# A change to a kernel

A Trainium2 kernel in raw Bass. Each change is traced through the code before it is run; then its result is given, and at the end why.

## The inputs

From the reference program:

~~~python
kernel_name = 'mk_adaln_d1_jaxref_r8_2db6c0'
_drawn_inputs = setup_inputs
def setup_inputs(seed: int=0):
    np.random.seed(seed)
    _w = jnp.asarray
    def _L0_attn_setup():
        import jax, jax.numpy as jnp
        import numpy as np
        BH = 32
        BW = 32
        key = jax.random.key(seed)
        k1, k2, k3, k4 = jax.random.split(key, 4)
        B, S, K, N = (2, 256, 512, 512)
        data = jax.random.normal(k1, (B, S, K), dtype=jnp.float32)
        weight = jax.random.normal(k2, (N, K), dtype=jnp.float32) * 0.02
        bias = jax.random.normal(k3, (N,), dtype=jnp.float32) * 0.02
        Nb, Kb = (N // BH, K // BW)
        block_on = jax.random.uniform(k4, (Nb, Kb)) < 0.3
        mask = jnp.repeat(jnp.repeat(block_on, BH, axis=0), BW, axis=1).astype(jnp.int32)
        return {'data': data, 'mask': mask, 'weight': weight, 'bias': bias}
    _L0_attn_in = _L0_attn_setup()
    def _L0_ffn_setup():
        import jax, jax.numpy as jnp
        import numpy as np
        DIM = 512
        HID = 1376
        R = 16
        SCALING = 32.0 / 16.0
        def _lora_linear(x, w, a, b):
            base = jnp.einsum('bsd,od->bso', x, w)
            low = jnp.einsum('bsr,or->bso', jnp.einsum('bsd,rd->bsr', x, a), b)
            return base + low * SCALING
        key = jax.random.key(seed)
        ks = jax.random.split(key, 10)
        s_in = 1.0 / np.sqrt(DIM)
        s_hid = 1.0 / np.sqrt(HID)
        return {'x': jax.random.normal(ks[0], (4, 256, DIM), jnp.float32), 'w1': jax.random.normal(ks[1], (HID, DIM), jnp.float32) * s_in, 'w3': jax.random.normal(ks[2], (HID, DIM), jnp.float32) * s_in, 'w2': jax.random.normal(ks[3], (DIM, HID), jnp.float32) * s_hid, 'lora_A1': jax.random.normal(ks[4], (R, DIM), jnp.float32) * s_in, 'lora_B1': jax.random.normal(ks[5], (HID, R), jnp.float32) * 0.02, 'lora_A3': jax.random.normal(ks[6], (R, DIM), jnp.float32) * s_in, 'lora_B3': jax.random.normal(ks[7], (HID, R), jnp.float32) * 0.02, 'lora_A2': jax.random.normal(ks[8], (R, HID), jnp.float32) * s_hid, 'lora_B2': jax.random.normal(ks[9], (DIM, R), jnp.float32) * 0.02}
    _L0_ffn_in = _L0_ffn_setup()
    _L0_c = _w((lambda *s: np.random.randn(*s).astype(np.float32) * 0.05)(2, 512))
    _L0_wmod = _w((lambda *s: np.random.randn(*s).astype(np.float32) * 0.05)(512, 6 * 512) * 512 ** (-0.5))
    _d = {'L0_attn_data': _L0_attn_in['data'], 'L0_attn_mask': _L0_attn_in['mask'], 'L0_attn_weight': _L0_attn_in['weight'], 'L0_attn_bias': _L0_attn_in['bias'], 'L0_ffn_w1': _L0_ffn_in['w1'], 'L0_ffn_w3': _L0_ffn_in['w3'], 'L0_ffn_w2': _L0_ffn_in['w2'], 'L0_ffn_lora_A1': _L0_ffn_in['lora_A1'], 'L0_ffn_lora_B1': _L0_ffn_in['lora_B1'], 'L0_ffn_lora_A3': _L0_ffn_in['lora_A3'], 'L0_ffn_lora_B3': _L0_ffn_in['lora_B3'], 'L0_ffn_lora_A2': _L0_ffn_in['lora_A2'], 'L0_ffn_lora_B2': _L0_ffn_in['lora_B2'], 'L0_c': _L0_c, 'L0_wmod': _L0_wmod}
    _x0 = _d['L0_attn_data']
    _d['L0_attn_data'] = jax.random.normal(jax.random.fold_in(jax.random.key(seed), 1), (2, 512, 512), dtype=_x0.dtype)
    del _x0
    return _d
def setup_inputs(seed=0):
    import zlib
    import numpy as np
    out = dict(_drawn_inputs(seed))
    spreads = {}
    factors = {'L0_attn_bias': 8.0}
    for name, (base, spread) in spreads.items():
        noise = np.random.default_rng([zlib.crc32(name.encode()), seed]).standard_normal(out[name].shape)
        drawn = base * np.exp(spread * noise) if base else spread * noise
        out[name] = jnp.asarray(drawn.astype(out[name].dtype))
    for name, factor in factors.items():
        out[name] = (out[name] * factor).astype(out[name].dtype)
    return out
~~~

## The kernel

This version passes the check below. Parts that the changes do not touch are left out, as marked.

~~~python
from contextlib import ExitStack
import numpy as np
import concourse.bass as bass
from concourse import mybir
P = 128
ALU = mybir.AluOpType
ACT = mybir.ActivationFunctionType
AX = mybir.AxisListType
F32 = mybir.dt.float32
F32R = mybir.dt.float32r
I32 = mybir.dt.int32
B, S, D, HID, R = 2, 512, 512, 1376, 16
# ... lines 13 to 16 left out
KT = D // P
T = S // P
TILES = B * T
NORMS = 2 * TILES
HT = -(-HID // P)
WIDTH = [min(P, HID - j * P) for j in range(HT)]
NB = D // BLOCK
HALF = D // 2
# ... lines 25 to 27 left out
QUAD = 32
SHIFT_A, SCALE_A, GATE_A, SHIFT_F, SCALE_F, GATE_F = range(6)
A2_COLS = -(-HT // 2) * P
# ... lines 31 to 38 left out
LORA_RAW = sum(hi - lo for lo, hi in LORA_CUTS[0:LORA_EARLY])
ROWS = 6
SELECT, UV_SELECT = 0, KT
KEEP_B = UV_SELECT + 2 * QUAD
KEEP_A, KEEP_UV, HALF_ON = KEEP_B + 1, KEEP_B + 2, KEEP_B + 3
CONST_COLS = HALF_ON + 2
# ... lines 45 to 50 stand in the diff
FIRST_MERGES = 2
def side_jobs():
# ... lines 53 to 59 stand in the diff
            jobs.append(("turn", STEP_TURN[s]))
    return jobs
SIDE_JOBS = side_jobs()
SIDE = {job: n for n, job in enumerate(SIDE_JOBS)}
def build(nc, x, x_cols, mask, weight, bias, ffn, lora, c, wmod_ca, wmod_sa, wmod, identity, blocks, consts, out):
    x_rows = x.rearrange("(b p t) d -> b p t d", b=B, p=P)
    out_rows = out.rearrange("b (p t) d -> b p t d", p=P)
    wmod_rows = wmod.rearrange("(k p) n -> p k n", p=P)
    with ExitStack() as ctx:
        def sb(name, shape, dt=F32, at=ctx):
            return at.enter_context(nc.sbuf_tensor(name, shape, dt))
        def sem(name):
            return ctx.enter_context(nc.semaphore(name))
        xt = sb("xt", [P, B, T, D])
        ht_hi = [sb(f"ht_hi{b}", [P, KT, S], F32R) for b in range(B)]
        ht_lo = [sb(f"ht_lo{b}", [P, KT, S], F32R) for b in range(B)]
# ... lines 76 to 84 left out
        shift = sb("shift", [P, KT, B])
        one_plus = sb("one_plus", [P, KT, B])
        stats = sb("stats", [P, 2, 6])
        moments = sb("moments", [P, NORMS, 2])
# ... lines 89 to 91 left out
        def weight_tiles(js, at):
            for j in js:
                up_hi.append(sb(f"w13_hi{j}", [P, KT, 2, WIDTH[j]], F32R, at))
                up_lo.append(sb(f"w13_lo{j}", [P, KT, 2, WIDTH[j]], F32R, at))
                down_hi.append(sb(f"w2_hi{j}", [P, D], F32R, at))
                down_lo.append(sb(f"w2_lo{j}", [P, D], F32R, at))
        up_hi, up_lo, down_hi, down_lo = [], [], [], []
        weight_tiles(range(1), ctx)
        with ExitStack() as early:
# ... lines 101 to 121 left out
            hbuf = sb("hbuf", [P, 2, S], at=early)
# ... lines 123 to 125 left out
        weight_tiles(range(1, HT), ctx)
        bias_sb = gate_row
        mid = [wa[:, t] for t in range(T)] + [work[:, t] for t in range(T)]
        gate_row_a = [mask_sb[:, b].bitcast(F32) for b in range(B)]
        acc = [ctx.enter_context(nc.psum_tensor(f"acc{t}", [P, D], F32)) for t in range(T)]
        up_a = ctx.enter_context(nc.psum_tensor("up_a", [P, S], F32))
        up_b = ctx.enter_context(nc.psum_tensor("up_b", [P, S], F32))
# ... lines 133 to 174 left out
        sa_ready = sem("sa_ready")
# ... lines 176 to 179 left out
        uv_ready = sem("uv_ready")
# ... lines 181 to 184 left out
        norm_rows_ready = sem("norm_rows_ready")
# ... lines 186 to 192 left out
        gates_ready = sem("gates_ready")
        gate_spread = sem("gate_spread")
        gate_copied = sem("gate_copied")
        gate_row_loaded = [[sem(f"gate_row_loaded{n}_{b}") for b in range(B)] for n in range(2)]
        stats_ready = sem("stats_ready")
        moments_ready = sem("moments_ready")
        exponent_ready = sem("exponent_ready")
        variance_ready = sem("variance_ready")
        rstd_ready = sem("rstd_ready")
        normed = sem("normed")
        turned = sem("turned")
        h_ready = sem("h_ready")
        high_ready = sem("high_ready")
        low_by_pool = sem("low_by_pool")
        low_by_dve = sem("low_by_dve")
        attn_out = sem("attn_out")
        attn_gated = sem("attn_gated")
        x1_by_pool = sem("x1_by_pool")
        x1_by_dve = sem("x1_by_dve")
# ... lines 212 to 216 left out
        h1_out = sem("h1_out")
        silu_ready = sem("silu_ready")
        h3_out = sem("h3_out")
        g_ready = sem("g_ready")
# ... lines 221 to 233 left out
        def weight_parts(r):
            j, n = divmod(r, 3)
            if n < 2:
                half = slice(n * KT // 2, (n + 1) * KT // 2)
                src = raw[:, r % SLOTS, 0:KT * WIDTH[j]].rearrange("p (k m n) -> p k m n", k=KT // 2, m=2)
                return src, up_hi[j][:, half], up_lo[j][:, half]
            return raw[0:WIDTH[j], r % SLOTS], down_hi[j][0:WIDTH[j]], down_lo[j][0:WIDTH[j]]
        def lora_place(n):
            start = sum(hi - lo for lo, hi in LORA_CUTS[n // LORA_EARLY * LORA_EARLY:n])
            return lora_raw[:, start:start + LORA_CUTS[n][1] - LORA_CUTS[n][0]]
        def turn_bank(q):
            return (up_a, up_b, side[0], side[1])[q]
        def merge_bank(r):
            return (up_b, up_a)[r] if r < FIRST_MERGES else side[SIDE[("merge", r)] % 2]
        def x1_done(i):
            by_pool = sum(m in X1_POOL for m in range(i + 1))
            return (x1_by_pool, by_pool) if i in X1_POOL else (x1_by_dve, i + 1 - by_pool)
        def x2_done(n):
            by_pool = sum(m in X2_POOL for m in range(n + 1))
            return (x2_by_pool, by_pool) if n in X2_POOL else (x2_by_dve, n + 1 - by_pool)
        def gate_bank(n):
            return side[SIDE[("gate", 1)] % 2] if n else up_b
        def moments_bank(b):
            return side[SIDE[("moments", 1)] % 2] if b else up_b
        def load_gates(queue, n, b):
            dst = gate_row if n else gate_row_a[b]
            for q in range(KT):
                row = q * QUAD + b
                queue.dma_start(dst[:, q * P:(q + 1) * P],
# ... lines 263 to 266 left out
        def _(sp):
# ... lines 268 to 297 left out
            for r in range(3 * HT):
# ... lines 299 to 301 left out
                elif r == 4:
                    sp.wait_ge(gates_ready, 1)
# ... lines 304 to 311 left out
            for b in range(B):
                sp.wait_ge(*((down_gated, T) if b else (gates_ready, 2)))
# ... lines 314 to 319 left out
        def _(pool):
# ... lines 321 to 324 left out
            for n, power in enumerate((-0.5, 0.5)):
                nc.gpsimd.memset(exponent[:, n], power).then_inc(exponent_ready, 1)
            def root(n, count, deviation=False):
                pool.wait_ge(moments_ready, n + count)
                at = slice(n, n + count)
                nc.gpsimd.tensor_scalar(rstd[:, at], moments[:, at, 1], EPS, None, ALU.add
                                        ).then_inc(variance_ready, count)
                pool.wait_ge(variance_ready, n + count)
                if deviation:
                    nc.gpsimd.tensor_tensor(moments[:, at, 1], rstd[:, at], exponent[:, 1, 0:count], ALU.pow
# ... lines 335 to 338 left out
            def x_low(k):
                pool.wait_ge(x_high_ready[1], k + 1)
                nc.gpsimd.tensor_tensor(ht_lo[1][:, k], x_chunk(1, k), f32(ht_hi[1][:, k]), ALU.subtract
                                        ).then_inc(x_low_ready[1], 1)
            def low(t):
                pool.wait_ge(high_ready, KT + t + 1)
                src = work[:, t].rearrange("p (k s) -> p k s", k=KT)
                tile = (slice(None), slice(None), slice(t * P, (t + 1) * P))
                nc.gpsimd.tensor_tensor(ht_lo[1][tile], src, f32(ht_hi[1][tile]), ALU.subtract
                                        ).then_inc(low_by_pool, 1)
            def spread(j):
                w = WIDTH[j]
                pool.wait_ge(parts_ready, 1 if j < 2 else LORA_EARLY + 1)
                pool.wait_ge(half_on_ready, 1)
                if j:
                    pool.wait_ge(merge_out, 3 * (j - 1) + 2)
                for n in range(2):
                    nc.gpsimd.tensor_scalar(b13[:, n, 0:w],
                                            f32(parts[:, LORA_B13 + j * P:LORA_B13 + j * P + w]),
                                            half_on[:, n:n + 1], None, ALU.mult).then_inc(b13_ready, 1)
            def add_x1(i):
                pool.wait_ge(attn_gated, i + 1)
                t = ORDER[i]
                nc.gpsimd.tensor_tensor(xt[:, 0, t], mid[t], xt[:, 0, t], ALU.add).then_inc(x1_by_pool, 1)
            def add_x2(n):
                b, t = divmod(n, T)
                pool.wait_ge(down_gated, n + 1)
                nc.gpsimd.tensor_tensor(xt[:, b, t], work[:, t], xt[:, b, t], ALU.add).then_inc(x2_by_pool, 1)
# ... lines 367 to 369 left out
            for k in range(1, KT):
                x_low(k)
            for i in X1_POOL:
                add_x1(i)
# ... lines 374 to 381 stand in the diff
            root(3 * T, 2)
            spread(5)
            root(3 * T + 2, 2)
            spread(6)
            low(0)
            spread(7)
            low(1)
            spread(8)
            low(2)
            spread(9)
            low(3)
            spread(10)
# ... lines 394 to 397 left out
        def _(act):
# ... lines 399 to 408 left out
            def ca_evacuate(n):
# ... lines 410 to 413 left out
                nc.scalar.activation(mod_rows[0:rows, 0:P], up_b[0:rows, 0:P], ACT.Copy).then_inc(ca_rows_ready, 1)
            def sa_evacuate():
                act.wait_ge(sa_out, 1)
                act.wait_ge(ca_cols_out, 2)
                nc.scalar.activation(mod_rows[:, 0:P], up_b[:, 0:P], ACT.Copy).then_inc(sa_rows_ready, 1)
            def mod_evacuate():
                act.wait_ge(mod_out, 1)
                act.wait_ge(gates_ready, 1)
                nc.scalar.activation(mod_rows[:], up_b[:, 0:HALF], ACT.Copy).then_inc(mod_rows_ready, 1)
            def x_high(b, k):
                act.wait_ge(xc_loaded[b][k], 16)
                nc.scalar.activation(ht_hi[b][:, k], x_chunk(b, k), ACT.Copy).then_inc(x_high_ready[b], 1)
            def masked_weight_high(b, k):
                act.wait_ge(wa_masked, k + 1)
                act.wait_ge(ca_ready, 2 if k else 1)
                nc.scalar.activation(wa_hi[b][:, k], wa[:, k], ACT.Identity, scale=scale_col(b, k)
                                     ).then_inc(wa_high_ready[b], 1)
            def norm_rows_evacuate(b):
                act.wait_ge(norm_rows_out, b + 1)
                at = slice(b * QUAD, b * QUAD + ROWS)
                nc.scalar.activation(norm_rows[at], moments_bank(b)[at], ACT.Copy).then_inc(norm_rows_ready, 1)
            def uv_high():
                act.wait_ge(uv_selected, 1)
                nc.scalar.activation(uv_parts[:], up_a[0:2 * QUAD], ACT.Copy).then_inc(uv_high_ready, 1)
            def gate_abs(n):
                act.wait_ge(gate_out, n + 1)
                act.wait_ge(*((cols_out, 1) if n else (sa_cols_out, 1)))
                nc.scalar.activation(mod_rows[:, 0:P], gate_bank(n)[:, 0:P], ACT.Abs, scale=2.0
                                     ).then_inc(gate_abs_ready, 1)
            def high(q):
                act.wait_ge(turned, q + 1)
                act.wait_ge(cols_ready, 1)
                act.wait_ge(attn_out, T)
# ... lines 447 to 455 stand in the diff
                act.wait_ge(turned, KT + t + 1)
                act.wait_ge(cols_ready, 1)
                src = side[SIDE[("turn", t)] % 2]
                for k in range(KT):
                    last = nc.scalar.activation(
                        work[:, t, k * P:(k + 1) * P], src[:, k * P:(k + 1) * P], ACT.Identity,
                        bias=shift[:, k, 1:2], scale=one_plus[:, k, 1:2])
                last.then_inc(h_ready, 1)
                act.wait_ge(h_ready, KT + t + 1)
                act.wait_ge(attn_out, TILES)
                nc.scalar.activation(ht_hi[1][:, :, t * P:(t + 1) * P], work[:, t].rearrange("p (k s) -> p k s", k=KT),
                                     ACT.Copy).then_inc(high_ready, 1)
            def weight_high(r):
                act.wait_ge(merged, r + 1)
                src, dst, _ = weight_parts(r)
                nc.scalar.activation(dst, src, ACT.Copy).then_inc(w_high_ready, 1)
            def lora_high(n):
                lo, hi = LORA_CUTS[n]
                act.wait_ge(lora_loaded[n], 16)
                nc.scalar.activation(parts[:, lo:hi], lora_place(n), ACT.Copy).then_inc(parts_high_ready, 1)
# ... lines 476 to 488 left out
            masked_weight_high(1, 3)
            x_high(1, 0)
            sa_evacuate()
# ... lines 492 to 516 stand in the diff
            for s in range(B * HT):
                w = WIDTH[s % HT]
                more = s + 1 < HT
                act.wait_ge(h1_out, s + 1)
# ... lines 521 to 528 stand in the diff
                act.wait_ge(g_ready, s + 1)
                nc.scalar.activation(g_hi[s % 2][0:w], g[0:w], ACT.Copy).then_inc(g_high_ready, 1)
                if more:
# ... lines 532 to 537 stand in the diff
        def _(dve):
            nc.vector.memset(f32(g_hi[0][:]), 1.0).then_inc(warm_ready, 1)
            def moment(n, src):
                if n >= 2:
# ... lines 542 to 544 left out
                nc.vector.bn_aggr(moments[:, n], stats[:, n % 2]).then_inc(moments_ready, 1)
            def moment_a(b, t):
                dve.wait_ge(x_loaded[b][t], 16)
                moment(NORM_A[b] + t, xt[:, b, t])
            def norm(n, b, t):
                dve.wait_ge(rstd_ready, n + 1)
                nc.vector.tensor_scalar(work[:, t], xt[:, b, t], moments[:, n, 0:1], rstd[:, n:n + 1],
                                        ALU.subtract, ALU.mult).then_inc(normed, 1)
            def norm_parts(b):
                dve.wait_ge(deviation_ready, b + 1)
                at = slice(NORM_A[b], NORM_A[b] + T)
                dve.wait_ge(norm_cols_cleared, 1)
                cols = norm_cols[:, :, b * QUAD:b * QUAD + ROWS].rearrange("p t (v c) -> p t v c", v=2)
                nc.vector.tensor_copy(cols[:, :, :, 0:2], moments[:, at].unsqueeze(3).broadcast_to([P, T, 2, 2])
                                      ).then_inc(norm_high_ready, 1)
                dve.wait_ge(norm_high_ready, b + 1)
                nc.vector.tensor_tensor(cols[:, :, :, 2], moments[:, at], f32(cols[:, :, :, 0]), ALU.subtract
                                        ).then_inc(norm_cols_ready, 1)
            def low(q):
                dve.wait_ge(high_ready, q + 1)
# ... lines 565 to 570 stand in the diff
                                        ).then_inc(x_low_ready[0], 1)
            def columns_ca(n):
                dve.wait_ge(uv_cols_cleared, 1)
                dve.wait_ge(ca_cols_out, n + 1)
                src = up_b[:, 2 * P:3 * P].rearrange("p (k r) -> p k r", k=KT)[:, 1:KT, 0:B] if n else up_b[:, P:P + B]
                scales = uv_cols[:, :, 0:2 * B].rearrange("p k (b v) -> p k b v", v=2)[:, :, :, 0]
                nc.vector.tensor_scalar(scales[:, 1:KT] if n else scales[:, 0], src, 1.0, None, ALU.add
                                        ).then_inc(ca_ready, 1)
            def columns_sa():
                dve.wait_ge(sa_cols_out, 1)
                shifts = uv_cols[:, :, 0:2 * B].rearrange("p k (b v) -> p k b v", v=2)[:, :, :, 1]
                nc.vector.tensor_copy(shifts, up_b[:, P:2 * P].rearrange("p (k r) -> p k r", k=KT)[:, :, 0:B]
                                      ).then_inc(sa_ready, 1)
            def columns_f():
                dve.wait_ge(cols_out, 1)
                src = up_b[:, 0:HALF].rearrange("p (c v h b) -> p v h c b", c=2, v=2, h=2)
                nc.vector.tensor_copy(shift[:].rearrange("p (h c) b -> p h c b", h=2), src[:, 0, :, :, 0:B])
                nc.vector.tensor_scalar(one_plus[:].rearrange("p (h c) b -> p h c b", h=2), src[:, 1, :, :, 0:B],
                                        1.0, None, ALU.add).then_inc(cols_ready, 1)
            def mask_sum(k):
                dve.wait_ge(mask_loaded[k], 16)
                nc.vector.tensor_reduce(mask_part[:, k * NB:(k + 1) * NB],
                                        mask_sb[:, k].rearrange("p (n c) -> p n c", c=BLOCK),
                                        AX.X, ALU.add).then_inc(mask_summed, 1)
            def mask_weight(k):
                blocks = slice(k * NB, (k + 1) * NB)
                dve.wait_ge(mask_out, k + 1)
                nc.vector.tensor_scalar(block_on[:, blocks], up_a[:, blocks], 0.0, None, ALU.is_gt
# ... lines 599 to 602 left out
                nc.vector.tensor_tensor(tile, tile, block_on[:, blocks].unsqueeze(2).broadcast_to([P, NB, BLOCK]),
                                        ALU.mult).then_inc(wa_masked, 1)
            def masked_weight_low(b, k):
                dve.wait_ge(wa_high_ready[b], k + 1)
                nc.vector.scalar_tensor_tensor(wa_lo[b][:, k], wa[:, k], scale_col(b, k), f32(wa_hi[b][:, k]),
                                               ALU.mult, ALU.subtract).then_inc(wa_low_ready[b], 1)
            def uv_sum():
                dve.wait_ge(uv_out, 1)
                dve.wait_ge(bias_loaded, 16 * B)
                nc.vector.tensor_tensor(uv_rows[:], up_a[:], bias_sb[:], ALU.add).then_inc(uv_rows_ready, 1)
            def uv_split():
                dve.wait_ge(uv_high_ready, 1)
                dve.wait_ge(const_loaded, 16)
                nc.vector.scalar_tensor_tensor(uv_parts[:], f32(uv_parts[:]), const[0:2 * QUAD, KEEP_UV:KEEP_UV + 1],
                                               up_a[0:2 * QUAD], ALU.mult, ALU.add).then_inc(uv_ready, 1)
            def gates_of(n):
                dst = (gates_a, gates_f)[n]
                dve.wait_ge(gate_abs_ready, n + 1)
                nc.vector.tensor_scalar(dst[:], gate_bank(n)[:, 0:P], 0.0, -0.5, ALU.is_ge, ALU.add
                                        ).then_inc(gate_sign_ready, 1)
                dve.wait_ge(gate_sign_ready, n + 1)
                nc.vector.scalar_tensor_tensor(dst[:], mod_rows[:, 0:P], 2 * GATE_MIN, dst[:], ALU.max, ALU.mult
                                               ).then_inc(gates_ready, 1)
            def lora_part(n):
                lo, hi = LORA_CUTS[n]
                keep = KEEP_A if n in LORA_A else KEEP_B
                dve.wait_ge(parts_high_ready, n + 1)
                nc.vector.scalar_tensor_tensor(parts[:, lo:hi], f32(parts[:, lo:hi]), const[:, keep:keep + 1],
                                               lora_place(n), ALU.mult, ALU.add).then_inc(parts_ready, 1)
            def attn_gate(b, i):
                t = ORDER[i]
                dve.wait_ge(attn_out, b * T + i + 1)
                dve.wait_ge(rstd_ready, NORM_A[b] + T)
                if b:
                    dve.wait_ge(gate_row_loaded[0][b], 16 * KT)
                    dve.wait_ge(turned, KT)
                else:
                    dve.wait_ge(gate_copied, 1)
                n = NORM_A[b] + t
                nc.vector.scalar_tensor_tensor(mid[b * T + t], attn[b][t][:], rstd[:, n:n + 1], gate_row_a[b],
                                               ALU.mult, ALU.mult).then_inc(attn_gated, 1)
            def add_x1(b, i):
                t = ORDER[i]
                dve.wait_ge(attn_gated, b * T + i + 1)
                nc.vector.tensor_tensor(xt[:, b, t], mid[b * T + t], xt[:, b, t], ALU.add).then_inc(x1_by_dve, 1)
            def merge(r):
                src, _, _ = weight_parts(r)
                rows = WIDTH[r // 3] if r % 3 == 2 else P
                cols = D if r % 3 == 2 else KT * WIDTH[r // 3]
# ... lines 652 to 654 left out
                nc.vector.scalar_tensor_tensor(w, merge_bank(r)[0:rows, 0:cols], SCALING, w,
                                               ALU.mult, ALU.add).then_inc(merged, 1)
            def weight_low(r):
                src, high, low_part = weight_parts(r)
                dve.wait_ge(w_high_ready, r + 1)
                nc.vector.tensor_tensor(low_part, src, f32(high), ALU.subtract).then_inc(w_ready, 1)
            def down_end(n):
                b, t = divmod(n, T)
# ... lines 663 to 666 left out
                nc.vector.tensor_tensor(work[:, t], acc[t][:], gate_row[:], ALU.mult).then_inc(down_gated, 1)
# ... lines 668 to 670 left out
                nc.vector.tensor_tensor(xt[:, b, t], work[:, t], xt[:, b, t], ALU.add).then_inc(x2_by_dve, 1)
# ... lines 672 to 690 left out
            for t in range(T):
                moment_a(0, t)
            masked_weight_low(1, 1)
            norm_parts(0)
# ... lines 695 to 711 stand in the diff
                if i == 1:
                    columns_f()
            merge(0)
            for i in range(2):
                norm(NORM_F[0] + i, 0, ORDER[i])
            merge(1)
            for i in range(2, T):
                norm(NORM_F[0] + i, 0, ORDER[i])
# ... lines 720 to 734 stand in the diff
                more = s + 1 < HT
                if s + 1 <= HT:
                    weight_low(3 * (s + 1) - 1)
                if more:
                    merge(3 * (s + 1))
                    merge(3 * (s + 1) + 1)
                    weight_low(3 * (s + 1))
# ... lines 742 to 747 stand in the diff
                if more:
                    merge(3 * (s + 1) + 2)
                dve.wait_ge(g_high_ready, s + 1)
# ... lines 751 to 758 stand in the diff
                    for i in range(T):
                        add_x1(1, i)
                elif s in (2, 3):
                    for t in (2 * s - 4, 2 * s - 3):
                        dve.wait_ge(x1_by_dve, T - len(X1_POOL) + ORDER.index(t) + 1)
# ... lines 764 to 767 left out
                if s == HT:
                    for n in range(T):
                        down_end(n)
            for n in range(T, TILES):
                down_end(n)
        @block.tensor
        def _(pe):
            def free_side(job):
                n = SIDE[job]
                if n < 2:
                    pe.wait_ge(h_ready, KT - 1 + n)
                else:
                    kind, index = SIDE_JOBS[n - 2]
                    if kind == "moments":
                        pe.wait_ge(norm_rows_ready, 2)
                    elif kind == "gate":
                        pe.wait_ge(gates_ready, 2)
                    elif kind == "turn":
                        pe.wait_ge(h_ready, KT + index + 1)
                    else:
                        pe.wait_ge(merged, index + 1)
                return side[n % 2]
            def turn(q):
                pe.wait_ge(normed, T)
                if q == 0:
                    pe.wait_ge(merged, FIRST_MERGES)
                elif q == 2:
                    pe.wait_ge(attn_gated, T)
                dst = turn_bank(q)
                for t in range(T):
                    last = nc.tensor.transpose(dst[:, t * P:(t + 1) * P], work[:, t, q * P:(q + 1) * P], ident[:])
                last.then_inc(turned, 1)
            def turn_tile(t):
                dst = free_side(("turn", t))
                pe.wait_ge(normed, T + t + 1)
                for k in range(KT):
                    last = nc.tensor.transpose(dst[:, k * P:(k + 1) * P], work[:, t, k * P:(k + 1) * P], ident[:])
                last.then_inc(turned, 1)
            def rows_ca(n):
                pe.wait_ge(ca_loaded[n], 16)
                for k in range(KT):
                    for q in range(1, KT) if n else (0,):
                        last = nc.tensor.matmul(up_b[q * QUAD:(q + 1) * QUAD, 0:P], silu_c[:, k], ca_sb[:, q, k],
                                                start=(k == 0), stop=(k == KT - 1))
                last.then_inc(ca_out, 1)
            def columns_ca(n):
                pe.wait_ge(ca_rows_ready, n + 1)
                rows = P if n else QUAD
                nc.tensor.transpose(up_b[:, (n + 1) * P:(n + 1) * P + rows], mod_rows[0:rows, 0:P],
                                    ident[0:rows, 0:rows]).then_inc(ca_cols_out, 1)
            def rows_sa():
                pe.wait_ge(sa_loaded, 16)
                pe.wait_ge(ca_ready, 2)
                for k in range(KT):
                    for q in range(KT):
                        last = nc.tensor.matmul(up_b[q * QUAD:(q + 1) * QUAD, 0:P], silu_c[:, k],
                                                sa_sb[:, k, q * P:(q + 1) * P], start=(k == 0), stop=(k == KT - 1))
                last.then_inc(sa_out, 1)
            def columns_sa():
                pe.wait_ge(sa_rows_ready, 1)
                nc.tensor.transpose(up_b[:, P:2 * P], mod_rows[:, 0:P], ident[:]).then_inc(sa_cols_out, 1)
            def uv():
                pe.wait_ge(sa_ready, 1)
                pe.wait_ge(block_on_ready, KT)
                pe.wait_ge(wa_masked, KT)
                for k in range(KT):
                    last = nc.tensor.matmul(up_a[k * QUAD:(k + 1) * QUAD], uv_cols[:, k], wa[:, k],
                                            start=True, stop=True)
                last.then_inc(uv_out, 1)
            def uv_select():
                pe.wait_ge(uv_rows_ready, 1)
                pe.wait_ge(const_loaded, 16)
                nc.tensor.matmul(up_a[0:2 * QUAD], const[:, UV_SELECT:UV_SELECT + 2 * QUAD], uv_rows[:],
# ... lines 841 to 846 stand in the diff
                                               f32(norm_cols[:, t, 0:b * QUAD + ROWS]), ident[:])
# ... lines 848 to 854 stand in the diff
                        last = nc.tensor.matmul(up_b[q * QUAD:(q + 1) * QUAD, 0:HALF], silu_c[:, k],
                                                wmod_sb[:, k, at:at + HALF], start=(k == 0), stop=(k == KT - 1))
                last.then_inc(mod_out, 1)
            def columns_f():
                pe.wait_ge(mod_rows_ready, 1)
                for c in range(2):
                    last = nc.tensor.transpose(up_b[:, c * P:(c + 1) * P], mod_rows[:, c * P:(c + 1) * P], ident[:])
                last.then_inc(cols_out, 1)
            def gate_rows(n):
                at = ((GATE_F if n else GATE_A) - GATE_A) * D
                dst = free_side(("gate", 1)) if n else up_b
                if n:
# ... lines 867 to 873 stand in the diff
                                                wmod_sb[:, k, at + q * P:at + (q + 1) * P],
                                                start=(k == 0), stop=(k == KT - 1))
# ... lines 876 to 884 stand in the diff
            def mask_blocks(k):
                blocks = slice(k * NB, (k + 1) * NB)
                pe.wait_ge(mask_summed, k + 1)
                if k:
                    pe.wait_ge(block_on_ready, k)
                nc.tensor.matmul(up_a[:, blocks], block_ones[:], mask_part[:, blocks],
                                 start=True, stop=True).then_inc(mask_out, 1)
            def attend(b, k, m, tiles):
# ... lines 893 to 895 left out
                elif m == 1:
# ... lines 897 to 899 left out
                h, w = ((ht_hi, wa_hi), (ht_hi, wa_lo), (ht_lo, wa_hi))[m]
                for t in tiles:
                    if b and k == 0 and m == 0 and t in ORDER[0:2]:
                        pe.wait_ge(attn_gated, ORDER.index(t) + 1)
                    nc.tensor.matmul(attn[b][t][:], h[b][:, k, t * P:(t + 1) * P], w[b][:, k],
                                     start=(k == 0 and m == 0), stop=False)
            def attend_end(b):
                pe.wait_ge(norm_rows_ready, b + 1)
                pe.wait_ge(uv_ready, 1)
                rows = slice(b * QUAD, b * QUAD + ROWS)
                for t in ORDER:
                    nc.tensor.matmul(attn[b][t][:], norm_rows[rows, t * P:(t + 1) * P], uv_parts[rows],
                                     start=False, stop=True).then_inc(attn_out, 1)
            def merge(r):
                j, n = divmod(r, 3)
                w = WIDTH[j]
# ... lines 916 to 922 stand in the diff
                if n < 2:
                    pe.wait_ge(b13_ready, 2 * (j + 1))
                    for k in range(KT // 2):
                        at = LORA_A13 + (n * KT // 2 + k) * P
                        last = nc.tensor.matmul(dst[:, k * 2 * w:(k + 1) * 2 * w], parts[:, at:at + P],
                                                b13[:, :, 0:w], start=True, stop=True)
                else:
                    if j == 2:
                        pe.wait_ge(parts_ready, len(LORA_CUTS))
# ... lines 932 to 952 stand in the diff
                pe.wait_ge(g_low_ready, s + 1)
                pe.wait_ge(w_ready, 3 * j + 3)
                if j == 0:
# ... lines 956 to 959 left out
                last = nc.tensor.matmul(acc[t][:], lo, down_hi[j][0:w], start=False, stop=(j == HT - 1))
                if j == HT - 1:
                    last.then_inc(down_out, 1)
# ... lines 963 to 993 left out
            attend(1, 0, 1, first)
            columns_sa()
            attend(1, 1, 0, first)
# ... lines 997 to 1011 stand in the diff
            for m in range(3):
                attend(1, 0, m, last_two)
            mod_rows_f()
# ... lines 1015 to 1024 left out
            for q in range(KT):
                turn(q)
            for s in range(B * HT):
                more = s + 1 < HT
                if s == HT:
# ... lines 1030 to 1048 stand in the diff
                    if t == 1 and more:
                        merge(3 * (s + 1) + 2)
                if s in STEP_TURN:
                    turn_tile(STEP_TURN[s])
            for t in range(T):
                down(B * HT - 1, t)
def launch_inputs(x, mask, weight, bias, w1, w3, w2, a1, b1, a3, b3, a2, b2, c, wmod):
    def by_feature(m):
        return m.reshape(KT, P, -1).transpose(1, 0, 2)
    ffn = np.zeros((3 * HT, P, D), np.float32)
    for j, w in enumerate(WIDTH):
        both = np.stack([by_feature(up[j * P:j * P + w].T) for up in (w1, w3)], axis=2)
# ... lines 1061 to 1065 left out
    for n, (a, b) in enumerate(((a1, b1), (a3, b3))):
# ... lines 1067 to 1070 left out
    for j, w in enumerate(WIDTH):
# ... lines 1072 to 1120 left out
~~~

## The check

Each version is built for the chip and then run in the instruction-level simulator with its race detector on. The run must end, and the outputs must be finite and agree with the reference within bounds. A version can fail by a data race, a semaphore race, a deadlock, NaN or inf, wrong values, a read of memory that it has not written, or a refusal by the build. The simulator fills memory that was never written with NaN and refuses most reads of bytes that still belong to an earlier tile.

## Change 1, to the kernel above

~~~diff
--- before.py
+++ after.py
@@ -45,6 +45,7 @@
 ORDER = (2, 3, 0, 1)
 NORM_A, NORM_F = (0, 2 * T), (T, 3 * T)
 X1_POOL = (0, 1)
+WHOLE_DVE = (0, 1)
 X2_POOL = (0, 1, 2, T, T + 2)
 STEP_TURN = {4: 0, 5: 1, 6: 2, 7: 3}
 MERGES = [("merge", r) for r in range(3 * HT)]
@@ -53,7 +54,7 @@
     jobs = [MERGES[2]]
     for s in range(HT):
         if s == 0:
-            jobs += [("moments", 1)] + MERGES[3:5] + [("gate", 1), MERGES[5]]
+            jobs += MERGES[3:5] + [("gate", 1), ("moments", 1), MERGES[5]]
         else:
             jobs += MERGES[3 * (s + 1):3 * (s + 2)]
         if s in STEP_TURN:
@@ -374,8 +375,8 @@
             spread(0)
             root(T, 2)
             root(T + 2, 2)
+            spread(1)
             root(2 * T, T, True)
-            spread(1)
             spread(2)
             spread(3)
             spread(4)
@@ -447,9 +448,7 @@
                 nc.scalar.activation(ht_hi[0][:, q], turn_bank(q)[:], ACT.Identity, bias=shift[:, q, 0:1],
                                      scale=one_plus[:, q, 0:1]).then_inc(high_ready, 1)
             def whole(q):
-                act.wait_ge(high_ready, q + 1)
-                if q >= 2:
-                    act.wait_ge(low_by_dve, q - 1)
+                act.wait_ge(low_by_dve, q - 1)
                 nc.scalar.activation(hbuf[:, q % 2], turn_bank(q)[:], ACT.Identity, bias=shift[:, q, 0:1],
                                      scale=one_plus[:, q, 0:1]).then_inc(h_ready, 1)
             def modulate_tile(t):
@@ -492,25 +491,22 @@
             x_high(1, 1)
             x_high(1, 2)
             x_high(1, 3)
+            gate_abs(0)
             norm_rows_evacuate(0)
-            gate_abs(0)
             uv_high()
+            act.wait_ge(gate_spread, 1)
+            nc.scalar.activation(gate_row_a[0], up_b[:], ACT.Copy).then_inc(gate_copied, 1)
             lora_high(0)
-            act.wait_ge(gate_spread, 1)
-            nc.scalar.activation(gate_row_a[0], up_a[:], ACT.Copy).then_inc(gate_copied, 1)
             lora_high(1)
             mod_evacuate()
             weight_high(0)
             lora_high(2)
             weight_high(1)
-            high(0)
-            high(1)
-            whole(0)
-            high(2)
-            high(3)
-            whole(1)
-            whole(2)
-            whole(3)
+            for q in range(KT):
+                high(q)
+            for q in range(KT):
+                if q not in WHOLE_DVE:
+                    whole(q)
             weight_high(2)
             for n in range(LORA_EARLY, len(LORA_CUTS)):
                 lora_high(n)
@@ -521,8 +517,6 @@
                 if s:
                     act.wait_ge(g_low_ready, s)
                 nc.scalar.activation(g[0:w], up_a[0:w], ACT.Silu).then_inc(silu_ready, 1)
-                if s == 0:
-                    norm_rows_evacuate(1)
                 if more:
                     weight_high(3 * (s + 1))
                     weight_high(3 * (s + 1) + 1)
@@ -532,6 +526,7 @@
                     weight_high(3 * (s + 1) + 2)
                 if s == 0:
                     gate_abs(1)
+                    norm_rows_evacuate(1)
                 if s in STEP_TURN:
                     modulate_tile(STEP_TURN[s])
         @block.vector
@@ -565,6 +560,10 @@
                 dve.wait_ge(h_ready, q + 1)
                 nc.vector.tensor_tensor(ht_lo[0][:, q], hbuf[:, q % 2], f32(ht_hi[0][:, q]), ALU.subtract
                                         ).then_inc(low_by_dve, 1)
+            def whole(q):
+                dve.wait_ge(high_ready, q + 1)
+                nc.vector.tensor_scalar(hbuf[:, q % 2], turn_bank(q)[:], one_plus[:, q, 0:1], shift[:, q, 0:1],
+                                        ALU.mult, ALU.add).then_inc(h_ready, 1)
             def x_low(k):
                 dve.wait_ge(x_high_ready[0], k + 1)
                 nc.vector.tensor_tensor(ht_lo[0][:, k], x_chunk(0, k), f32(ht_hi[0][:, k]), ALU.subtract
@@ -695,17 +694,17 @@
             columns_sa()
             masked_weight_low(1, 2)
             uv_sum()
+            gates_of(0)
             masked_weight_low(1, 3)
-            gates_of(0)
             uv_split()
             nc.vector.tensor_copy(half_on[:], const[:, HALF_ON:HALF_ON + 2]).then_inc(half_on_ready, 1)
-            lora_part(0)
             for i in range(T):
                 attn_gate(0, i)
-            lora_part(1)
             for i in range(T):
                 if i not in X1_POOL:
                     add_x1(0, i)
+            lora_part(0)
+            lora_part(1)
             for i in range(T):
                 dve.wait_ge(*x1_done(i))
                 moment(NORM_F[0] + i, xt[:, 0, ORDER[i]])
@@ -720,15 +719,10 @@
             weight_low(0)
             weight_low(1)
             lora_part(2)
-            moment_a(1, 0)
-            low(0)
-            moment_a(1, 1)
-            low(1)
-            moment_a(1, 2)
-            low(2)
-            moment_a(1, 3)
-            low(3)
-            norm_parts(1)
+            for q in range(KT):
+                if q in WHOLE_DVE:
+                    whole(q)
+                low(q)
             merge(2)
             for s in range(B * HT):
                 w = WIDTH[s % HT]
@@ -742,6 +736,12 @@
                     weight_low(3 * (s + 1) + 1)
                 if s == 0:
                     lora_part(LORA_EARLY)
+                    for t in range(T):
+                        moment_a(1, t)
+                    norm_parts(1)
+                elif s == 1:
+                    for i in range(T):
+                        attn_gate(1, i)
                 dve.wait_ge(silu_ready, s + 1)
                 dve.wait_ge(h3_out, s + 1)
                 nc.vector.tensor_tensor(g[0:w], up_b[0:w], g[0:w], ALU.mult).then_inc(g_ready, 1)
@@ -751,8 +751,6 @@
                 nc.vector.tensor_tensor(g_lo[s % 2][0:w], g[0:w], f32(g_hi[s % 2][0:w]),
                                         ALU.subtract).then_inc(g_low_ready, 1)
                 if s == 0:
-                    for i in range(T):
-                        attn_gate(1, i)
                     gates_of(1)
                     lora_part(LORA_EARLY + 1)
                 elif s == 1:
@@ -841,6 +839,8 @@
                                  start=True, stop=True).then_inc(uv_selected, 1)
             def turn_moments(b):
                 pe.wait_ge(norm_cols_ready, b + 1)
+                if not b:
+                    pe.wait_ge(gates_ready, 1)
                 dst = free_side(("moments", 1)) if b else up_b
                 for t in range(T):
                     last = nc.tensor.transpose(dst[0:b * QUAD + ROWS, t * P:(t + 1) * P],
@@ -848,7 +848,7 @@
                 last.then_inc(norm_rows_out, 1)
             def mod_rows_f():
                 pe.wait_ge(wmod_f_loaded, 16)
-                pe.wait_ge(gates_ready, 1)
+                pe.wait_ge(gate_copied, 1)
                 for k in range(KT):
                     for q in range(4):
                         at = ((SHIFT_F, SCALE_F)[q // 2] - GATE_A) * D + q % 2 * HALF
@@ -867,7 +867,7 @@
                     pe.wait_ge(wmod_gf_loaded, 16)
                 else:
                     pe.wait_ge(wmod_ga_loaded, 16)
-                    pe.wait_ge(norm_rows_ready, 1)
+                    pe.wait_ge(sa_ready, 1)
                 for k in range(KT):
                     for q in range(KT):
                         last = nc.tensor.matmul(dst[q * QUAD:(q + 1) * QUAD, 0:P], silu_c[:, k],
@@ -876,9 +876,9 @@
                 last.then_inc(gate_out, 1)
             def spread_gate():
                 pe.wait_ge(gates_ready, 1)
-                pe.wait_ge(uv_ready, 1)
+                pe.wait_ge(norm_rows_ready, 1)
                 for q in range(KT):
-                    last = nc.tensor.matmul(up_a[:, q * P:(q + 1) * P],
+                    last = nc.tensor.matmul(up_b[:, q * P:(q + 1) * P],
                                             const[:, SELECT + q:SELECT + q + 1].broadcast_to([P, P]),
                                             gates_a[:], start=True, stop=True)
                 last.then_inc(gate_spread, 1)
@@ -916,7 +916,7 @@
                 if r == 0:
                     pe.wait_ge(cols_ready, 1)
                 elif r == 1:
-                    pe.wait_ge(gate_copied, 1)
+                    pe.wait_ge(uv_ready, 1)
                 else:
                     free_side(("merge", r))
                 dst = merge_bank(r)
@@ -932,21 +932,30 @@
                     at, b2 = LORA_A2 + (j // 2) * P, LORA_B2 + j % 2 * D
                     last = nc.tensor.matmul(dst[0:w], parts[:, at:at + w], parts[:, b2:b2 + D], start=True, stop=True)
                 last.then_inc(merge_out, 1)
-            def up(s, n, dst, signal):
+            def up_high(s, n, dst):
                 b, j = divmod(s, HT)
                 w = WIDTH[j]
                 pe.wait_ge(w_high_ready, 3 * j + 2)
-                for m, (w_part, h) in enumerate([(up_hi, ht_hi), (up_lo, ht_hi), (up_hi, ht_lo)]):
+                for m, w_part in enumerate((up_hi, up_lo)):
                     if m == 1:
                         pe.wait_ge(w_ready, 3 * j + 2)
                     for k in range(KT):
                         if s == 0 and m == 0:
                             pe.wait_ge(high_ready, k + 1)
-                        elif s == 0 and m == 2:
-                            pe.wait_ge(low_by_dve, k + 1)
-                        last = nc.tensor.matmul(dst[0:w], w_part[j][:, k, n], h[b][:, k],
-                                                start=(m == 0 and k == 0), stop=(m == 2 and k == KT - 1))
+                        nc.tensor.matmul(dst[0:w], w_part[j][:, k, n], ht_hi[b][:, k],
+                                         start=(m == 0 and k == 0), stop=False)
+            def up_rest(s, n, dst, signal):
+                b, j = divmod(s, HT)
+                w = WIDTH[j]
+                for k in range(KT):
+                    if s == 0:
+                        pe.wait_ge(low_by_dve, k + 1)
+                    last = nc.tensor.matmul(dst[0:w], up_hi[j][:, k, n], ht_lo[b][:, k],
+                                            start=False, stop=(k == KT - 1))
                 last.then_inc(signal, 1)
+            def up(s, n, dst, signal):
+                up_high(s, n, dst)
+                up_rest(s, n, dst, signal)
             def down(s, t):
                 b, j = divmod(s, HT)
                 w = WIDTH[j]
@@ -997,15 +1006,15 @@
             attend(1, 1, 1, first)
             uv()
             attend(1, 0, 2, first)
-            turn_moments(0)
+            gate_rows(0)
             attend(1, 2, 0, first)
             uv_select()
+            turn_moments(0)
             attend(1, 1, 2, first)
-            gate_rows(0)
             attend(1, 2, 1, first)
+            spread_gate()
             attend(1, 3, 0, first)
             attend_end(0)
-            spread_gate()
             attend(1, 3, 1, first)
             attend(1, 2, 2, first)
             attend(1, 3, 2, first)
@@ -1030,19 +1039,27 @@
                     pe.wait_ge(high_ready, KT + T)
                     pe.wait_ge(low_by_pool, T)
                 pe.wait_ge(*((silu_ready, s) if s else (h_ready, 1)))
-                up(s, 0, up_a, h1_out)
-                if s == 0:
+                if s:
+                    up(s, 0, up_a, h1_out)
+                else:
+                    up_high(0, 0, up_a)
+                    pe.wait_ge(h_ready, 2)
+                    up_high(0, 1, up_b)
+                    up_rest(0, 0, up_a, h1_out)
                     pe.wait_ge(parts_ready, LORA_EARLY)
                     merge(2)
-                    turn_moments(1)
+                if s == 1:
+                    attend_end(1)
                 if more:
                     merge(3 * (s + 1))
                     merge(3 * (s + 1) + 1)
-                pe.wait_ge(*((g_ready, s) if s else (h_ready, 2)))
-                up(s, 1, up_b, h3_out)
-                if s == 0:
-                    attend_end(1)
+                if s:
+                    pe.wait_ge(g_ready, s)
+                    up(s, 1, up_b, h3_out)
+                else:
+                    up_rest(0, 1, up_b, h3_out)
                     gate_rows(1)
+                    turn_moments(1)
                 for t in range(T):
                     if s:
                         down(s - 1, t)
~~~

### Trace

1. Hunks in order.
- Constants: `WHOLE_DVE = (0, 1)`; the job list for `side` becomes merge2, merge3, merge4, gate1, moments1, merge5.
- Pool: `spread(1)` moves before `root(2 * T, T, True)`.
- ACT `whole`: now waits only on `low_by_dve`, and runs for q = 2, 3 only.
- ACT order: `gate_abs(0)` earlier; the gate copy reads `up_b`; `norm_rows_evacuate(1)` moves after `gate_abs(1)`.
- DVE: new `whole(q)` writes `hbuf` and increments `h_ready`; `gates_of(0)`, `attn_gate`, `lora_part`, `moment_a(1, t)` and `norm_parts(1)` move.
- PE: `turn_moments(0)`, `mod_rows_f`, `gate_rows(0)`, `spread_gate` and `merge(1)` get new waits; `up` is split into `up_high` and `up_rest`; step s = 0 is reordered.

2. Early use of `up_b`. Is each new tenant ordered after the last reader? `gate_rows(0)` waits `sa_ready` 1, DVE's final read of the shift columns. `turn_moments(0)` waits `gates_ready` 1, after `gates_of(0)` has read the bank and `gate_abs(0)` before it. `spread_gate` waits `norm_rows_ready` 1, ACT's read of the moments rows. `mod_rows_f` waits `gate_copied` 1, ACT's read of the spread gate. The chain closes, each link on a reader's increment.

3. Early use of `up_a`. `merge_bank(1)` is `up_a`; its last reader is now `uv_split`, which increments `uv_ready`, and `merge(1)` waits for it. `gate_row_a[0]` is filled by ACT after `gate_spread`, which follows `gates_ready`; its bytes are `mask_sb`, and the mask sums that read them precede `uv` through `block_on_ready`. That closes.

4. DVE `whole(q)` as an instruction: one PSUM tensor input, two [P, 1] fp32 scalars, an SBUF output. That is legal. It reads `turn_bank(q)` after `high_ready` q + 1, so ACT's `high(q)` has left the bank. `one_plus` and `shift` were written by DVE's `columns_f`. `high(q)` waits `cols_ready`, and DVE's wait on `high_ready` therefore follows it. The first write, `shift`, carries no increment of its own, but it precedes `one_plus` in the strict FIFO and `high` already used it.

5. Who increments `h_ready` now? DVE emits, in order, whole(0), low(0), whole(1), low(1), low(2), low(3). ACT emits high(0) to high(3), then whole(2), whole(3).
- whole(0): waits `high_ready` 1, then increments `h_ready` to 1.
- low(0): waits `h_ready` 1, then increments `low_by_dve` to 1.
- whole(1) on DVE: waits `high_ready` 2, then increments `h_ready`.
- whole(2) on ACT: `act.wait_ge(low_by_dve, q - 1)` is 1, met by low(0); it then increments `h_ready`.
Is whole(2) ordered after whole(1)? The only edge into it from DVE is low(0), issued before whole(1). The engines are independent processors, as the Trainium skill's architecture page states, so after low(0) the two run with nothing between them. The second increment of `h_ready` may come from either.

6. Which waits does that touch? In `low(1)`, `dve.wait_ge(h_ready, q + 1)` asks for 2 and means that `hbuf[:, 1]` is written. whole(0) plus whole(2) can meet it while whole(1) is still writing that slot. Being on one engine does not help: the Trainium skill's VectorE page warns that the DRAIN does not make a same-engine read-after-write safe without a semaphore. On PE, `pe.wait_ge(h_ready, 2)` before `up_high(0, 1, up_b)` means that whole(1) has read `turn_bank(1)`, which is `up_b`; it too can be met by whole(2), leaving a matmul write against a DVE read of one bank.
The value 3 is sound: whole(3) waits `low_by_dve` 2, so it follows low(1) in DVE order. Without whole(3), three increments need whole(0), whole(1) and whole(2). Value 4 needs all four. Only value 2 is ambiguous. This is a semaphore race.

7. `hbuf` reuse: whole(2) overwrites slot 0 after low(0); whole(3) overwrites slot 1 after `low_by_dve` 2, low(1). Those two waits are right, and dropping the `high_ready` wait on ACT costs nothing, since ACT's own `high(q)` only read the same bank and wrote another buffer.

8. PE at s = 0 with the new job indices: merge2 = 0, merge3 = 1, merge4 = 2, gate1 = 3, moments1 = 4, merge5 = 5. PE emits merge(2), merge(3), merge(4), gate_rows(1), turn_moments(1), then merge(5) at t == 1, matching the list. Banks alternate 0, 1, 0, 1, 0, 1.
- gate1 waits `merged` 4 and moments1 waits `merged` 5; DVE performs merge(3) and merge(4) early in step 0.
- merge5 has n - 2 = 3, which is `("gate", 1)`, so PE waits `gates_ready` 2. Before the change that entry was merge4.
Who makes `gates_ready` 2? `gates_of(1)`, on DVE at the end of step 0.

9. Can `gates_of(1)` be reached? In DVE's step 0, `merge(3 * (s + 1) + 2)`, merge(5), stands before the `g_high_ready` wait, the `g_lo` subtract and `gates_of(1)`. merge(5) reads the bank that PE's merge(5) fills; its wait lines are left out, though the read has no meaning before `merge_out` 6. On ACT, `weight_high(5)` waits `merged` 6 and stands before `gate_abs(1)`, on which `gates_of(1)` depends. So PE merge(5) waits for gates_of(1), that waits for gate_abs(1) behind weight_high(5), that waits for DVE merge(5), and DVE merge(5) needs PE merge(5). The cycle is closed apart from the unseen wait in DVE `merge`: a deadlock in step 0, later than step 6's waits.

10. The split `up`: `start` is set only at m = 0, k = 0 in `up_high`, and `stop` only in `up_rest` at k = 3. `up_a` and `up_b` are separate banks, so two open groups do not clear each other. PE's writes to `up_a` follow `h_ready` 1, which only whole(0) can supply. `attn_gate(1, i)` moved to step 1, and PE's `attend_end(1)` precedes h1 of that step; its `norm_rows_ready` 2 comes from ACT's step 0. No further fault is seen there.

11. Weighing. Two faults stand. `h_ready` is incremented by DVE and ACT in no fixed order while low(1) and PE wait for 2; this lack of order is in the program whatever the timing, and its waits are met before step 0's merges. The cycle through merge(5), gate_abs(1) and gates_of(1) stops the run afterwards. With the race detector on, the ambiguous wait is expected to be reported first; the deadlock is the close second, should the detector let the race go by.

Verdict before the run: it fails with a semaphore race (chance of passing: 2 in 100).

### Result

The version failed with a semaphore race.

~~~text
SemaphoreRace: DVE (I-798) waits for semaphore $204 h_ready >= 2, which can be met by DVE (I-795) (incremented it to 2) and also by Activation (I-406) (incremented it to 3): on hardware the wait may pass after either.
~~~

## Trying a fix

Steps 5 and 6 found this: DVE I-798 is low(1), waiting for h_ready 2; DVE I-795 is whole(1), Activation I-406 is ACT's whole(2). ACT's whole needs a wait on h_ready. Step 9's cycle also needs gate_abs(1) and gates_of(1) ahead of the merge(5) work.

~~~diff
--- before.py
+++ after.py
@@ -450,4 +450,5 @@
             def whole(q):
                 act.wait_ge(low_by_dve, q - 1)
+                act.wait_ge(h_ready, q)
                 nc.scalar.activation(hbuf[:, q % 2], turn_bank(q)[:], ACT.Identity, bias=shift[:, q, 0:1],
                                      scale=one_plus[:, q, 0:1]).then_inc(h_ready, 1)
@@ -523,8 +524,9 @@
                 act.wait_ge(g_ready, s + 1)
                 nc.scalar.activation(g_hi[s % 2][0:w], g[0:w], ACT.Copy).then_inc(g_high_ready, 1)
+                if s == 0:
+                    gate_abs(1)
                 if more:
                     weight_high(3 * (s + 1) + 2)
                 if s == 0:
-                    gate_abs(1)
                     norm_rows_evacuate(1)
                 if s in STEP_TURN:
@@ -746,4 +748,6 @@
                 dve.wait_ge(h3_out, s + 1)
                 nc.vector.tensor_tensor(g[0:w], up_b[0:w], g[0:w], ALU.mult).then_inc(g_ready, 1)
+                if s == 0:
+                    gates_of(1)
                 if more:
                     merge(3 * (s + 1) + 2)
@@ -752,5 +756,4 @@
                                         ALU.subtract).then_inc(g_low_ready, 1)
                 if s == 0:
-                    gates_of(1)
                     lora_part(LORA_EARLY + 1)
                 elif s == 1:
~~~

whole(2) now follows the increment to 2, and whole(3) the increment to 3, so every h_ready count names its writers. gate_abs(1) and gates_of(1) need only PE's gate_rows(1), which precedes PE's merge(5), so gates_ready reaches 2 before that merge needs it. The remaining risk is a left-out wait in the moved moments, attn_gate(1, i) or down paths, which likely still hold. Chance of passing: 80 in 100.

The patched version passed the check.

The check found no semaphore race and no other fault in the patched version, which was not run on a chip. The wait on `h_ready` cures the race, but holds whole(2) until whole(1) ends, and for whole(3) it adds nothing that the counts need, since ACT's own whole(2) comes first. No run tested the moves against step 9's cycle alone, and that cycle rests on a left-out wait in DVE `merge`. "need only PE's gate_rows(1)" is false: `gate_abs(1)` also waits for `cols_out`, and in the patch it stands behind ACT's wait on `g_ready`.

## Why change 1 failed

The rule, from the message: a wait that does not need them all must not be meetable by increments of different engines in no fixed order. Before the change ACT alone incremented `h_ready`, in order.

A chip could meet the fault (not run): low(1) could read `hbuf[:, 1]` early, and PE could write `up_b` while whole(1) reads it, a bank collision on the PSUM page of the Trainium skill.

The trace in hindsight. The forecast was right; steps 5 and 6 decided it, and the message confirms that value 2 is ambiguous between DVE and ACT.

Step 10 is false in one place: "PE's `attend_end(1)` precedes h1 of that step"; in the code `up(s, 0, up_a, h1_out)` comes first and `if s == 1: attend_end(1)` follows.

The job indices 0 to 5 and the waits in steps 8 and 9 recount correctly. Step 9's deadlock rests on left-out lines of DVE `merge`, and neither result shows it. The patched version keeps the job order, in which merge(5) waits for `gates_ready` 2, but has `gate_abs(1)` ahead of `weight_high(5)` on ACT and `gates_of(1)` ahead of merge(5) on DVE, so it does not have that cycle.

To carry over. When part of a loop's work moves to a second engine but keeps the old counting semaphore, list each threshold's possible incrementers. An increment that the threshold does not count must be ordered after the wait, or after the increments that it does count; otherwise the count no longer names which item finished.
